# A change to a kernel

A Trainium2 kernel in raw Bass. Each change is traced through the code before it is run; then its result is given, and at the end why.

## The inputs

From the reference program:

~~~python
kernel_name = 'mk_audio_tower_d2_tok_audfeat1024_r4_10583d'
~~~

The reference program's inputs, by name, type and shape:

~~~text
x: float32 [64, 64, 256]
L0_tok_W1: float32 [1024, 256]
L0_tok_b1: float32 [256]
L0_tok_W2: float32 [256, 256]
L0_tok_b2: float32 [256]
L0_attn_w_q: float32 [256, 256]
L0_attn_w_k: float32 [256, 256]
L0_attn_w_v: float32 [256, 256]
L0_attn_w_o: float32 [256, 256]
L0_ffn_w_gate: float32 [256, 8]
L0_ffn_w_expert: float32 [256, 256]
L0_ffn_b_expert: float32 [256]
L1_attn_phazor_real: float32 [256]
L1_attn_phazor_imag: float32 [256]
L1_attn_phazor_init_real: float32 [256]
L1_attn_phazor_init_imag: float32 [256]
L1_attn_last_conv_real: float32 [256]
L1_attn_last_conv_imag: float32 [256]
L1_ffn_Wg: float32 [256, 8]
L1_ffn_W1: float32 [8, 256, 512]
L1_ffn_W2: float32 [8, 256, 512]
L1_ffn_W3: float32 [8, 512, 256]
~~~

## The kernel

This version passes the check below. Parts that the changes do not touch are left out, as marked.

~~~python
from contextlib import ExitStack
import concourse.bass as bass
from concourse import mybir
F32 = mybir.dt.float32
BF16 = mybir.dt.bfloat16
I32 = mybir.dt.int32
ALU = mybir.AluOpType
ACT = mybir.ActivationFunctionType
AX = mybir.AxisListType.X
def audio_tower_kernel(
    nc, x, W1, b1, W2, b2, w_q, w_k, w_v, w_o, w_gate, w_expert, b_expert,
    ph_re, ph_im, pi_re, pi_im, lc_re, lc_im, Wg, M1, M2, M3, out,
):
    P = 128
    B, V, T_IN = x.shape
    DM = W1.shape[1]
    CH = DM // P
    STRIDE = 8
    L = T_IN // STRIDE
    NTOK = B * L
    TILES = NTOK // P
    TS = 4
    STEPS = TILES // TS
    SB = B // STEPS
    SN = TS * P
    BT = P // L
# ... lines 27 to 46 left out
    assert L == 32 and BT == TS and HD == 16 and STEPS == 4 and SLOTS % 2 == 1 and FULL % 2 == 1
# ... lines 48 to 52 left out
    with ExitStack() as ctx:
# ... lines 54 to 90 left out
        H = sb("H", [P, TILES, DM])
# ... lines 92 to 111 left out
        VX_W = BT * TS * NH * VW
# ... lines 113 to 118 left out
        Vx = part(M1s, 0, BT * TS * NH * VW).rearrange("p (b t h n) -> p b t h n", b=BT, t=TS, h=NH)
# ... lines 120 to 190 left out
        psum = ctx.enter_context(nc.psum_tensor("psum", [P, 8, 512], F32))
        bank = [psum[:, i, :] for i in range(8)]
# ... lines 193 to 208 left out
        v_chain, v_ask, v_batch_in, v_xq_rows, v_batch_att, v_oq_rows = (
            sem(n) for n in "v_chain v_ask v_batch_in v_xq_rows v_batch_att v_oq_rows".split())
# ... lines 211 to 221 left out
        p_abs_sum, p_ternaryT, p_layer1, p_layer2, p_batch_in, p_xqT = (
            sem(n) for n in "p_abs_sum p_ternaryT p_layer1 p_layer2 p_batch_in p_xqT".split())
# ... lines 224 to 231 left out
        a_norm3, a_norm4, a_ternaryT, a_pad, a_hidden, a_xqT = (
            sem(n) for n in "a_norm3 a_norm4 a_ternaryT a_pad a_hidden a_xqT".split())
# ... lines 234 to 245 left out
        def done(slot, lag):
            return max(0, min(STEPS, slot - lag + 1))
        def together_of(i):
            return i - (D_LAG - B_LAG) + 1
        def step_of(slot, lag):
            i = slot - lag
            return i if 0 <= i < STEPS else None
        LAGS = range(6)
# ... lines 254 to 256 left out
        def _(sp):
# ... lines 258 to 283 left out
            for i in range(STEPS):
                sp.wait_ge(a_qkv, TS * (i + 1))
                if i > 0:
                    sp.wait_ge(p_values, BT * i)
                for b in range(BT):
# ... lines 289 to 298 left out
            sp.wait_ge(p_values, BT * STEPS)
            sp.wait_ge(p_layer2, TS * STEPS)
            sp.dma_start(M1s[:], M1.rearrange("e (c p) h -> p e c h", p=P)).then_inc(d_moe, 16)
            for i in range(STEPS):
# ... lines 303 to 305 left out
                sp.dma_start(acc_tiles[:, TS * i:TS * (i + 1), :], H[:, TS * i:TS * (i + 1), :]).then_inc(d_acc[i], 16)
# ... lines 307 to 312 left out
        def _(pool):
# ... lines 314 to 330 left out
            gp.affine_select(out=bm, in_=bm, compare_op=ALU.is_ge, fill=0.0, base=0,
                             pattern=[[-L, BT], [0, L]], channel_multiplier=1).then_inc(g_const, 1)
            pool.wait_ge(g_const, 17)
            gp.affine_select(out=bm, in_=bm, compare_op=ALU.is_ge, fill=0.0, base=L - 1,
                             pattern=[[L, BT], [0, L]], channel_multiplier=-1).then_inc(g_const, 1)
# ... lines 336 to 366 left out
            for slot in range(SLOTS_OF_STEPS):
                iA, iB, iC, iD, iN, iS = (step_of(slot, lag) for lag in LAGS)
                if iA == 0:
# ... lines 370 to 378 left out
                if iD is not None:
# ... lines 380 to 385 left out
                if iN is not None:
                    wait(pool, a_norm3, TS * iN)
# ... lines 388 to 390 left out
                if iD is not None:
# ... lines 392 to 465 left out
        def _(act):
            a = nc.scalar
            def pad(i):
                act.wait_ge((d_x0, d_x1)[i % 2], 32 * (i // 2 + 1))
                a.activation(xin[64:128, i % 2, :, T_IN - STRIDE:T_IN],
                             xin[64:128, i % 2, :, T_IN - STRIDE - 1:T_IN - STRIDE].to_broadcast([64, SB, STRIDE]),
                             ACT.Copy).then_inc(a_pad, 1)
            def sort_x(i):
                act.wait_ge(a_pad, i + 1)
                if i == 0:
                    for r in range(RH):
                        a.activation(xr[:, 0, r], xin_r[:, 0, r], ACT.Copy).then_inc(a_plane, 1)
                    return
                wait(act, p_layer1, CH * (i - 1))
                a.activation(xr[:, i % 2, 0:RH], xin_r[:, i % 2, 0:RH], ACT.Copy).then_inc(a_sorted, 1)
            for n, v in enumerate((ph_re, ph_im, pi_re, pi_im, lc_re, lc_im)):
                act.dma_start(vec[:, n, :], v.rearrange("(c p) -> p c", p=P),
                              allow_slow_non_contiguous=True).then_inc(d_vec, 16)
            act.dma_start(b1c[:], b1.rearrange("(c p) -> p c", p=P), allow_slow_non_contiguous=True).then_inc(d_b, 16)
            act.dma_start(biases[:, 0, :], b2.partition_broadcast(P)).then_inc(d_b, 16)
            act.dma_start(biases[:, 1, :], b_expert.partition_broadcast(P)).then_inc(d_b, 16)
            pad(0)
            sort_x(0)
            act.wait_ge(v_exp, 1)
            a.activation(sv[:, 4, :], sv[:, 5, :], ACT.Exp, scale=-1.0).then_inc(a_decay, 1)
            act.wait_ge(d_b, 48)
            def exps(i, batches):
                for b in batches:
                    act.wait_ge(v_less_max, BT * i + b + 1)
                    a.activation(Eb[:, b % 2], Eb[:, b % 2], ACT.Exp).then_inc(a_exp, 1)
            def gate_exp(i):
                act.wait_ge(v_gate_in, i + 1)
                a.activation(r0[:, 3], r0[:, 2], ACT.Exp).then_inc(a_gate, 1)
            def norm(S, i, rows, ready, signal):
                act.wait_ge(ready, i + 1)
                for t in range(TS):
                    a.activation(rows[:, t, :], H[:, TS * i + t, :], ACT.Identity, bias=S["am"][:, t:t + 1],
                                 scale=S["rstd"][:, t:t + 1]).then_inc(signal, 1)
            def att_columns(i):
                act.wait_ge(p_oqT, i + 1)
                wait(act, p_proj, TS * i)
                a.activation(oqT[:].rearrange("p c n -> p (c n)"), bank[3].bitcast(BF16), ACT.Copy).then_inc(a_oqT, 1)
            def norm2_columns(i):
                act.wait_ge(p_norm2T, i + 1)
                a.activation(xT.rearrange("p c n -> p (c n)"), banks(0), ACT.Copy).then_inc(a_norm2T, 1)
            def expert_rows(i):
                wait(act, v_ffn_added, i)
                for t in range(TS):
                    act.wait_ge(p_expert, TS * i + t + 1)
                    a.activation(EO[:, t, :], bank[6 + t % 2][:, 0:DE], ACT.Copy).then_inc(a_expert, 1)
            for slot in range(SLOTS_OF_STEPS):
                iA, iB, iC, iD, iN, iS = (step_of(slot, lag) for lag in LAGS)
                together = iB is not None and iD is not None
                def hidden(c):
                    act.wait_ge(p_layer1, CH * iA + c + 1)
                    wait(act, p_layer2, TS * iA)
                    a.activation(h1T[:, c, :], bank[6 + c], ACT.Relu, bias=b1c[:, c:c + 1]).then_inc(a_hidden, 1)
                if iA is not None:
                    if iA + 1 < STEPS:
                        pad(iA + 1)
                    hidden(0)
                    if iA == 0:
                        hidden(1)
                    if iA + 1 < STEPS:
                        sort_x(iA + 1)
                if iN is not None:
                    gate_exp(iN)
                if together:
                    act.wait_ge(v_norm1_in, together_of(iB))
                    wait(act, p_expert, TS * done(slot - 1, D_LAG))
                    wait(act, v_xq_rows, iB)
                    for t in range(TS):
                        r = a.activation(x1[:, t, :], H[:, TS * iB + t, :], ACT.Identity, bias=nm1[:, t:t + 1],
                                         scale=SB1["rstd"][:, t:t + 1])
                    r.then_inc(a_norm1, 1)
                    act.wait_ge(v_att_scale, together_of(iB))
                    for t in range(TS):
                        r = a.activation(O[iD % 2][:, t, :], O[iD % 2][:, t, :], ACT.Copy, bias=MAGIC,
                                         scale=SD["s"][:, t:t + 1])
# ... lines 545 to 563 stand in the diff
                        a.activation(WT[:, c].rearrange("p w d -> p (w d)"), bank[4 + c].bitcast(BF16), ACT.Copy
                                     ).then_inc(a_ternaryT, 1)
                if iD is not None:
                    att_columns(iD)
                if iB is not None:
# ... lines 569 to 574 stand in the diff
                    wait(act, d_vp, 16 * BT * TS * iB)
                    if iB == 0:
                        act.wait_ge(g_const, 19)
                    for t in range(TS):
                        act.wait_ge(p_qkv, TS * iB + t + 1)
                        qk = bank[(3, 5)[t % 2]]
                        a.activation(qtok[:, t, :], qk[:, 0:DM], ACT.Copy, scale=SB1["sw"][:, 0, t:t + 1])
                        a.activation(ktok[:, 0, DM * t:DM * (t + 1)], qk[:, DM:2 * DM], ACT.Copy,
                                     scale=SB1["sw"][:, 1, t:t + 1])
# ... lines 584 to 590 stand in the diff
                    norm(SE, iN, N3, v_norm3_in, a_norm3)
                    act.wait_ge(p_norm3T, iN + 1)
                    wait(act, v_state_re, iN)
                    wait(act, g_input_im, iN)
                    a.activation(xT3, banks(0), ACT.Copy).then_inc(a_norm3T, 1)
                if iD is not None:
                    wait(act, v_xq_rows, done(slot, B_LAG))
                    norm2_columns(iD)
                if iD is not None:
                    if iD == 0:
                        act.wait_ge(d_zero, 16)
                    expert_rows(iD)
                if iB is not None:
                    act.wait_ge(v_qk, iB + 1)
                    kT = ktok[:, 1, :].rearrange("p (t n k) -> p t n k", t=TS, n=DBLK)
                    for h in range(2):
                        r = a.activation(KT[:, :, :, 32 * h:32 * (h + 1)], kT, ACT.Copy, scale=head_mask[:, h:h + 1])
                    r.then_inc(a_k_masked, 1)
            def norm4_columns(i):
                act.wait_ge(p_norm4T, i + 1)
                wait(act, p_logits, i)
                a.activation(x4T[i].rearrange("p c n -> p (c n)"), banks(0), ACT.Copy).then_inc(a_norm4T, 1)
            def table_rows(n):
                act.wait_ge(v_hot, n + 1)
                a.activation(tables[n][:, :, :, 1, :], in_slot[n], ACT.Copy, scale=row_p[:, 0:1]).then_inc(a_part, 1)
            def gap_exp(n, ts):
                act.wait_ge(v_logit_gap, n)
                a.activation(rs[:, 4, ts], rs[:, 3, ts], ACT.Exp).then_inc(a_pair_gate, 1)
            gate_exp(2)
            act.wait_ge(v_probsT, BT * STEPS)
            norm(SR, 0, X4[0], v_norm4_in, a_norm4)
            act.wait_ge(d_vp, 16 * BT * TS * STEPS)
            norm4_columns(0)
            att_columns(STEPS - 1)
            act.wait_ge(p_values, BT * STEPS)
            norm(SR, 1, X4[1], v_norm4_in, a_norm4)
            norm4_columns(1)
            act.wait_ge(p_scores, BT * STEPS)
            norm(SE, 2, N3_of[2], v_norm3_in, a_norm3)
            act.wait_ge(p_norm3T, 3)
            act.wait_ge(v_state_re, 2)
            act.wait_ge(g_input_im, 2)
            a.activation(xT3, banks(4), ACT.Copy).then_inc(a_norm3T, 1)
            norm2_columns(STEPS - 1)
            gap_exp(1, slice(0, EARLY))
            expert_rows(STEPS - 1)
            table_rows(0)
            gate_exp(3)
            a.activation(silu_ready[:], row_p[:], ACT.Silu)
            def last_norm3():
                act.wait_ge(d_xs[0], 16)
                norm(SE, 3, N3_of[3], v_norm3_in, a_norm3)
            def last_norm3_columns():
                act.wait_ge(p_norm3T, STEPS)
                act.wait_ge(v_columns_read, 1)
                for c in range(CH):
                    r = a.activation(xT3[:, SN * c:SN * (c + 1)], bank[(1, 7)[c]], ACT.Copy)
                r.then_inc(a_norm3T, 1)
            def late_norm4(i):
                wait(act, p_logits, i)
                norm(SR, i, X4[i], v_norm4_in, a_norm4)
            def late_norm4_columns(i):
                act.wait_ge(p_norm4T, i + 1)
                act.wait_ge(p_logits, i)
                for c in range(CH):
                    r = a.activation(x4T[i][:, c, :], bank[(1, 7)[c]], ACT.Copy)
                r.then_inc(a_norm4T, 1)
            def slot_rows(j, u):
                act.wait_ge(p_slotT, j + 1)
                a.activation(xrT[:, u].rearrange("p c n -> p (c n)"), bank[0][:, 0:DM], ACT.Copy).then_inc(a_slotT, 1)
            def slot_silu(j, u):
                act.wait_ge(p_up_h, j + 1)
                a.activation(sil[:, u, :], bank[2], ACT.Silu).then_inc(a_silu, 1)
            def slot_act(j, u):
                act.wait_ge(p_actT, j + 1)
                a.activation(actT[:, u].rearrange("p c n -> p (c n)"), bank[4 + u], ACT.Copy).then_inc(a_actT, 1)
            def slot_out(j):
                act.wait_ge(p_down, j + 1)
                if j == 0:
# ... lines 670 to 709 left out
        def _(dve):
# ... lines 711 to 723 left out
            def sort_x(i):
                dve.wait_ge(a_pad, i + 1)
                if i == 0:
                    for r in range(RH, STRIDE):
                        v.tensor_copy(xr[:, 0, r], xin_r[:, 0, r]).then_inc(v_plane, 1)
                    return
                wait(dve, p_layer1, CH * (i - 1))
                v.tensor_copy(xr[:, i % 2, RH:STRIDE], xin_r[:, i % 2, RH:STRIDE]).then_inc(v_sorted, 1)
            sort_x(0)
# ... lines 733 to 793 left out
            def ssm_tables():
                answered()
                ln(v.memset(CT[:, :, 0:1], 1.0))
                ln(v.memset(ST[:, :, 0:1], 0.0))
                ln(v.tensor_tensor(CT[:, :, 1:2], one(t[12]), one(t[3]), ALU.mult))
                ln(v.tensor_tensor(ST[:, :, 1:2], one(t[13]), one(t[3]), ALU.mult))
                own()
                n = 1
                while n < L:
                    cn = CT[:, :, n:n + 1].to_broadcast([P, CH, n])
                    sn = ST[:, :, n:n + 1].to_broadcast([P, CH, n])
                    q = [tmpT[:, k, :, 0:n] for k in range(4)]
                    ln(v.tensor_tensor(q[0], CT[:, :, 1:n + 1], cn, ALU.mult))
                    ln(v.tensor_tensor(q[1], ST[:, :, 1:n + 1], sn, ALU.mult))
                    ln(v.tensor_tensor(q[2], CT[:, :, 1:n + 1], sn, ALU.mult))
                    ln(v.tensor_tensor(q[3], ST[:, :, 1:n + 1], cn, ALU.mult))
                    own()
                    ln(v.tensor_tensor(CT[:, :, n + 1:2 * n + 1], q[0], q[1], ALU.subtract))
                    ln(v.tensor_tensor(ST[:, :, n + 1:2 * n + 1], q[2], q[3], ALU.add))
                    own()
                    n *= 2
                q = [tmpT[:, k] for k in range(4)]
                bc = lambda k: one(vec[:, k, :]).to_broadcast([P, CH, L])
                ln(v.tensor_tensor(q[0], CT[:, :, 0:L], bc(2), ALU.mult))
                ln(v.tensor_tensor(q[1], ST[:, :, 0:L], bc(3), ALU.mult))
                ln(v.tensor_tensor(q[2], CT[:, :, 0:L], bc(3), ALU.mult))
                ln(v.tensor_tensor(q[3], ST[:, :, 0:L], bc(2), ALU.mult))
                own()
                ln(v.tensor_tensor(Wr[:], q[0], q[1], ALU.add))
                ln(v.tensor_tensor(Wi[:], q[3], q[2], ALU.subtract))
                own()
                c1, s1 = CT[:, :, 1:2], ST[:, :, 1:2]
                ln(v.tensor_tensor(one(t[14]), one(vec[:, 4, :]), c1, ALU.mult))
                ln(v.tensor_tensor(one(t[15]), one(vec[:, 5, :]), s1, ALU.mult))
                ln(v.tensor_tensor(one(t[16]), one(vec[:, 4, :]), s1, ALU.mult))
                ln(v.tensor_tensor(one(t[17]), one(vec[:, 5, :]), c1, ALU.mult))
                own()
                ln(v.tensor_tensor(t[14], t[14], t[15], ALU.subtract))
                ln(v.tensor_tensor(t[16], t[16], t[17], ALU.add))
                own()
                dve.wait_ge(a_decay, 1)
                ln(v.tensor_tensor(t[18], t[14], t[4], ALU.mult))
                ln(v.scalar_tensor_tensor(t[19], t[16], -1.0, t[4], ALU.mult, ALU.mult))
# ... lines 837 to 862 left out
            def minus_max(i, b):
                m = mx[:, b % 2, :]
                s_ = bank[b % 2].rearrange("p (h k) -> p h k", k=32)
                dve.wait_ge(p_scores, BT * i + b + 1)
                ln(v.tensor_reduce(m, s_, AX, ALU.max))
                own()
                wait(dve, v_probsT, BT * i + b - 1)
                v.tensor_tensor(Eb[:, b % 2], s_, m.rearrange("p (h a) -> p h a", a=1).to_broadcast([P, NH, 32]),
                                ALU.subtract).then_inc(v_less_max, 1)
            def turn(i, b):
                dve.wait_ge(a_exp, BT * i + b + 1)
                wait(dve, p_values, BT * i + b - 1)
# ... lines 875 to 897 left out
            def expert_added(i, z):
# ... lines 899 to 911 left out
                for t_ in range(TS):
                    n = TS * i + t_
                    r = v.scalar_tensor_tensor(H[:, n, :], EO[:, t_, 0:DM], rg[:, 5, t_:t_ + 1], H[:, n, :],
# ... lines 915 to 917 left out
                norm_stats(SE, lambda t_: H[:, TS * i + t_, :])
# ... lines 919 to 951 left out
            def ssm_added(i, S, rows):
                dve.wait_ge(p_ssm_rows, i + 1)
                hh = H[:, TS * i:TS * (i + 1), :].rearrange("p t d -> p (t d)")
# ... lines 955 to 960 left out
                norm_stats(S, lambda t_: H[:, TS * i + t_, :])
# ... lines 962 to 988 left out
            def att_added(i):
                for t_ in range(TS):
                    dve.wait_ge(p_proj, TS * i + 2 * (t_ // 2) + 2)
                    hrow = H[:, TS * i + t_, :]
                    ln(v.scalar_tensor_tensor(hrow, bank[6 + t_ // 2][:, DM * (t_ % 2):DM * (t_ % 2 + 1)],
                                              SD["sw"][:, 0, t_:t_ + 1], hrow, ALU.mult, ALU.add))
                own()
                v.engine_nop().then_inc(v_att_added, 1)
                norm_stats(SD, lambda t_: H[:, TS * i + t_, :])
                ask_rstd(SD)
            def att_norm2(i):
                answered()
                for t_ in range(TS):
                    r = v.tensor_scalar(O[i % 2][:, t_, :], H[:, TS * i + t_, :], SD["mv"][:, t_, 0:1],
                                        SD["rstd"][:, t_:t_ + 1], ALU.subtract, ALU.mult)
                r.then_inc(v_norm2, 1)
            for slot in range(SLOTS_OF_STEPS):
                iA, iB, iC, iD, iN, iS = (step_of(slot, lag) for lag in LAGS)
                if iD is not None:
                    Oi = O[iD % 2]
                    att_stats(iD)
                if iB is not None:
                    i = iB
                    dve.wait_ge(a_embed, i + 1)
                    norm_stats(SB1, lambda t_: H[:, TS * i + t_, :])
                    ask_rstd(SB1)
                    def batch_var(later=0):
                        answered(later)
                        ln(v.tensor_tensor(SB1["bs"][:, 1, :], SB1["mv"][:, :, 1], SB1["rstd"][:], ALU.mult))
                        own()
                        v.tensor_tensor(SB1["bs"][:, 0, :], SB1["bs"][:, 1, :], SB1["rstd"][:], ALU.mult
                                        ).then_inc(v_batch_in, 1)
                if iN is not None:
                    if iN == 0:
                        dve.wait_ge(g_const, 24)
                    top_expert(iN)
                together = iB is not None and iD is not None
                if iD is not None:
                    att_center(iD)
                    if iB is not None:
                        batch_var(later=1)
                        v.scalar_tensor_tensor(nm1[:], SB1["mv"][:, :, 0], -1.0, SB1["rstd"][:], ALU.mult, ALU.mult
                                               ).then_inc(v_norm1_in, 1)
                    own()
                    scales(SD, Oi[:], [(3, 1.0)])
                    if together:
                        v.engine_nop().then_inc(v_att_scale, 1)
                    else:
                        att_quant(iD)
                elif iB is not None:
                    batch_var()
                if iC is not None:
                    minus_max(iC, 0)
                    minus_max(iC, 1)
                if iB is not None:
                    if not together:
                        mean, r_ = SB1["mv"][:, :, 0], SB1["rstd"]
                        for t_ in range(TS):
                            ln(v.tensor_scalar(x1[:, t_, :], H[:, TS * iB + t_, :], mean[:, t_:t_ + 1],
                                               r_[:, t_:t_ + 1], ALU.subtract, ALU.mult))
                    dve.wait_ge(p_batch_in, iB + 1)
                    ask(v.tensor_scalar(SB1["bve"][:], bank[2][:, 0:TS], EPS, None, ALU.add))
                    wait(dve, a_qkv, TS * iB)
                    if together:
                        dve.wait_ge(a_norm1, together_of(iB))
                    own()
                    scales(SB1, x1[:], [(0, HD ** -0.5), (1, 1.0), (2, 1.0)])
                    if not together:
                        for t_ in range(TS):
                            ln(v.tensor_scalar(x1[:, t_, :], x1[:, t_, :], SB1["s"][:, t_:t_ + 1], MAGIC,
                                               ALU.mult, ALU.add))
                        own()
                    v.engine_nop().then_inc(v_scales, 1)
                if together:
                    dve.wait_ge(a_att_quant, together_of(iB))
                    wait(dve, p_oqT, iD)
                    v.tensor_scalar(oq[:], Oi[:], MAGIC, 127.0, ALU.subtract, ALU.min).then_inc(v_oq_rows, 1)
                    dve.wait_ge(a_in_quant, together_of(iB))
# ... lines 1067 to 1076 stand in the diff
                    if iS == 0:
                        dve.wait_ge(a_k_masked, STEPS)
                        dve.wait_ge(g_decay, 1 + CH)
                    state_re(iS)
                if iC is not None:
                    turn(iC, 0)
# ... lines 1083 to 1088 stand in the diff
                if iD is not None:
                    att_added(iD)
                if iS is not None:
                    state_im(iS)
                if iC is not None:
                    turn(iC, 2)
                    turn(iC, 3)
                if iD is not None:
                    att_norm2(iD)
                if iB is not None:
                    dve.wait_ge(a_qkv, TS * (iB + 1))
                    wait(dve, p_scores, BT * iB)
                    wait(dve, a_k_masked, iB)
                    if iB == 0:
                        dve.wait_ge(p_ternaryT, CH)
                    v.transpose(QT[:].rearrange("p t n k -> p (t n k)"), qtok[:].rearrange("p t d -> p (t d)"))
                    v.transpose(ktok[:, 1, :], ktok[:, 0, :]).then_inc(v_qk, 1)
                if iC == STEPS - 1:
                    state_turn(0)
                    state_re(1)
                if iC is not None:
                    dve.wait_ge(p_values, BT * (iC + 1))
                    wait(dve, p_norm2T, iC - 1)
                    HB = NH // 4
                    rows = [bank[2 + k][:, 0:HB * TS * VW].rearrange("p (h t n) -> p h t n", h=HB, t=TS)
                            for k in range(4)]
                    recs = [rec[:, :, HB * k:HB * (k + 1)].rearrange("p t (h a) -> p h t a", a=1) for k in range(4)]
                    for k in range(4):
                        ln(v.reciprocal(recs[k], rows[k][:, :, :, HD:VW]))
                    own()
                    for k in range(4):
                        ln(v.tensor_tensor(O[iC % 2][:, :, HB * HD * k:HB * HD * (k + 1)].rearrange("p t (h d) -> p h t d", d=HD),
                                           rows[k][:, :, :, 0:HD], recs[k].to_broadcast([P, HB, TS, HD]), ALU.mult))
                    own()
                    v.engine_nop().then_inc(v_att_rows, 1)
            eb = lambda a_, n_: a_.rearrange("p (a e) -> p a e", a=1).to_broadcast([P, n_, E])
            kt = lambda a_, n_: a_.rearrange("p k (t a) -> p k t a", a=1).to_broadcast([P, 2, a_.shape[2], n_])
            place, slot_in, row_of = (slot_of[:, n] for n in range(3))
            count, F, F_end, F_off, F_at, F_lim = (tb[:, n, :] for n in range(6))
            blocks, used, rest, R_end, R_off, R_at, R_lim, left, W_lim, last_at, F_new, F_skip = (
                tb[:, n, :] for n in range(6, 18))
            def top_two(lo, n, z):
                ts = slice(lo, lo + n)
                here = lg[:, ts, :]
                ln(v.tensor_copy(here, z[:, 0:n * E].rearrange("p (t e) -> p t e", e=E)))
                own()
                best(here, rs[:, 0, ts], rs[:, 1, ts], ra[:, 0, ts], ra[:, 2, ts], ra[:, 3, ts])
                ln(v.scalar_tensor_tensor(ra[:, 4, ts], ra[:, 0, ts], -1e30, here, ALU.mult, ALU.add))
                own()
                best(ra[:, 4, ts], rs[:, 2, ts], rs[:, 1, ts], ra[:, 1, ts], ra[:, 2, ts], ra[:, 3, ts])
                v.tensor_tensor(mask2[:, ts, :], ra[:, 0, ts], ra[:, 1, ts], ALU.add).then_inc(v_mask2, 1)
                v.tensor_tensor(rs[:, 3, ts], rs[:, 2, ts], rs[:, 0, ts], ALU.subtract).then_inc(v_logit_gap, 1)
            def ranks(lo, n, z):
                ln(v.tensor_copy(ra[:, 7, lo:lo + n, :], z[:, 0:n * E].rearrange("p (t e) -> p t e", e=E)))
                own()
            def whole(out, counts, half):
                ln(v.tensor_scalar(out, counts, half, 1.0 / P, ALU.add, ALU.mult))
                own()
                ln(v.tensor_scalar(out, out, MAGIC, None, ALU.add))
                own()
                ln(v.tensor_scalar(out, out, MAGIC, None, ALU.subtract))
                own()
            def full_blocks(counts):
                whole(F, counts, -(P - 1) / 2)
                ln(v.tensor_tensor_scan(F_end, ones_e[:], F, 0.0, ALU.mult, ALU.add))
                ln(v.tensor_scalar(F_lim, F, float(P), None, ALU.mult))
                own()
                ln(v.tensor_tensor(F_off, F_end, F, ALU.subtract))
                own()
                ln(v.tensor_scalar(F_at, F_off, float(P), -1.0, ALU.mult, ALU.add))
                own()
            def used_blocks():
                ln(v.tensor_scalar(left, F_off, -1.0, float(FULL_EARLY), ALU.mult, ALU.add))
                own()
                ln(v.tensor_tensor(used, left, F, ALU.min))
                own()
                ln(v.tensor_scalar(used, used, 0.0, None, ALU.max))
                own()
                ln(v.tensor_scalar(R_lim, used, float(P), None, ALU.mult))
# ... lines 1168 to 1439 left out
        def _(pe):
            mm = nc.tensor.matmul
            tr = nc.tensor.transpose
            def layer1(i, slot, c):
# ... lines 1444 to 1448 left out
                wait(pe, a_expert, TS * done(slot - 1, D_LAG))
# ... lines 1450 to 1462 left out
            def layer2(i):
                pe.wait_ge(a_hidden, CH * (i + 1))
                if i == 0:
                    pe.wait_ge(d_w2, 16)
                    pe.wait_ge(v_biases, 1)
                for t in range(TS):
                    z = bank[6 + t // 2][:, DM * (t % 2):DM * (t % 2 + 1)]
                    for c in range(CH):
                        mm(z, h1T[:, c, P * t:P * (t + 1)], W2s[:, c, :], start=(c == 0), stop=False)
                    mm(z, ones_b[:], bias3[:, 0, :], start=False, stop=True).then_inc(p_layer2, 1)
            def scores(i, slot, batches):
                pe.wait_ge(a_k_masked, i + 1)
                wait(pe, a_norm2T, done(slot - 1, D_LAG))
                wait(pe, a_norm3T, done(slot - 1, N_LAG))
                for b in batches:
                    wait(pe, v_less_max, BT * i + b - 1)
                    for n in range(DBLK):
                        for t in range(TS):
                            last = mm(bank[b % 2][32 * t:32 * t + 32, 64 * n:64 * n + 64],
                                      QT[32 * b:32 * b + 32, t, n, :], KT[32 * b:32 * b + 32, t, n, :],
                                      start=True, stop=True)
                    last.then_inc(p_scores, 1)
            def values(i, slot, batches):
                pe.wait_ge(d_vp, 16 * BT * TS * (i + 1))
                wait(pe, a_qkv, TS * done(slot, B_LAG))
                pe.wait_ge(v_probsT, BT * i + batches[-1] + 1)
# ... lines 1489 to 1506 left out
                last.then_inc(p_norm3T, 1)
            def norm4_columns(i, z):
                for t in range(TS):
                    pe.wait_ge(a_norm4, TS * i + t + 1)
                    for c in range(CH):
                        last = tr(z[c][:, P * t:P * (t + 1)], X4[i][:, t, P * c:P * (c + 1)], ident[:])
                last.then_inc(p_norm4T, 1)
            def logits(i, z):
                pe.wait_ge(a_norm4T, i + 1)
                for t in range(TS):
                    for c in range(CH):
                        last = mm(z[:, E * t:E * (t + 1)], x4T[i][:, c, P * t:P * (t + 1)],
                                  Wgs[:, c, :], start=(c == 0), stop=(c == CH - 1))
                last.then_inc(p_logits, 1)
            def places0(i, to):
                pe.wait_ge(v_gate_in, i + 1)
                mk = mask_b[:]
                z = to[:, 0:TS * E].rearrange("p (t e) -> p t e", e=E)
                here = TS * i
                mm(z, tri_b[:], mk[:, here:here + TS, :], start=True, stop=False)
                for n in range(here):
                    mm(z, ones_b[:], mk[:, n:n + 1, :].to_broadcast([P, TS, E]), start=False, stop=False)
                for t in range(TS - 1):
                    last = mm(z[:, t + 1:TS, :], ones_b[:], mk[:, here + t:here + t + 1, :].to_broadcast([P, TS - 1 - t, E]),
                              start=False, stop=(t == TS - 2))
                last.then_inc(p_places, 1)
            def att_mean(i):
                pe.wait_ge(v_batch_att, i + 1)
                mm(bank[3][:, 0:2 * TS], batch_mean[:], SD["bs"][:].rearrange("p a t -> p (a t)"),
                   start=True, stop=True).then_inc(p_batch_att, 1)
            def att_columns(i):
                pe.wait_ge(v_oq_rows, i + 1)
                for c in range(CH):
                    for t in range(TS):
                        last = tr(bank[3].bitcast(BF16)[:, SN * c + P * t:SN * c + P * (t + 1)],
                                  oq[:, t, P * c:P * (c + 1)], ident_b[:])
                last.then_inc(p_oqT, 1)
            def att_proj(i):
                pe.wait_ge(a_oqT, i + 1)
                for t in range(TS):
                    for c in range(CH):
                        last = mm(bank[6 + t // 2][:, DM * (t % 2):DM * (t % 2 + 1)], oqT[:, c, P * t:P * (t + 1)],
                                  WT[:, c, 3, :], start=(c == 0), stop=(c == CH - 1))
                    last.then_inc(p_proj, 1)
            def norm2_columns(i):
                pe.wait_ge(v_norm2, i + 1)
                for c in range(CH):
                    for t in range(TS):
                        last = tr(bank[c][:, P * t:P * (t + 1)], O[i % 2][:, t, P * c:P * (c + 1)], ident[:])
                last.then_inc(p_norm2T, 1)
            def expert_rows(i):
                pe.wait_ge(a_norm2T, i + 1)
                pe.wait_ge(v_att_added, i + 1)
                for t in range(TS):
                    wait(pe, a_expert, TS * i + t - 1)
                    z = bank[6 + t % 2]
                    mm(z[:, 0:DE], xT[:, 0, P * t:P * (t + 1)], WE[:, 0, :], start=True, stop=False)
                    mm(z[:, 0:DM], ones_b[:], bias3[:, 1, :], start=False, stop=False)
                    mm(z[:, 0:DE], xT[:, 1, P * t:P * (t + 1)], WE[:, 1, :], start=False, stop=True
                       ).then_inc(p_expert, 1)
            for slot in range(SLOTS_OF_STEPS):
                iA, iB, iC, iD, iN, iS = (step_of(slot, lag) for lag in LAGS)
                if iA is not None:
                    layer1(iA, slot, 0)
                if iA == 0:
                    pe.wait_ge(g_const, 19)
                    pe.wait_ge(v_abs_sum, 1)
                    mm(bank[2][:, 0:4], ones[:], wsum[:], start=True, stop=True).then_inc(p_abs_sum, 1)
                if iD is not None:
                    pe.wait_ge(v_att_rows, done(slot - 1, C_LAG))
                    att_mean(iD)
                if iN is not None:
                    places0(iN, bank[6])
                if iB is not None:
                    pe.wait_ge(v_batch_in, iB + 1)
                    wait(pe, v_att_rows, done(slot - 1, C_LAG))
                    mm(bank[2][:, 0:TS], batch_mean[:], SB1["bs"][:, 0, :], start=True, stop=True).then_inc(p_batch_in, 1)
                if iC is not None:
# ... lines 1585 to 1590 stand in the diff
                    for c in range(CH):
                        for w in range(4):
                            for o in range(CH):
# ... lines 1594 to 1601 stand in the diff
                    pe.wait_ge(v_xq_rows, iB + 1)
                    for c in range(CH):
                        for t in range(TS):
# ... lines 1605 to 1610 stand in the diff
                    wait(pe, v_kept, done(slot, N_LAG))
                    att_proj(iD)
                if iB is not None:
                    if iB == 0:
                        pe.wait_ge(a_ternaryT, CH)
                    pe.wait_ge(a_xqT, iB + 1)
                    wait(pe, a_oqT, done(slot, D_LAG))
                    pe.wait_ge(v_xq_rows, iB + 1)
                    for t in range(TS):
                        wait(pe, a_qkv, TS * iB + t - 1)
                        for c in range(CH):
                            mm(bank[(3, 5)[t % 2]], xqT[:, c, P * t:P * (t + 1)],
                               WT[:, c, 0:2, :].rearrange("p w d -> p (w d)"), start=(c == 0), stop=(c == CH - 1))
                        for c in range(CH):
# ... lines 1625 to 1630 stand in the diff
                    wait(pe, v_less_max, BT * done(slot, C_LAG))
                    wait(pe, a_norm2T, done(slot - 1, D_LAG))
                    norm3_columns(iN, bank[0:2])
                if iC is not None:
                    values(iC, slot, range(2, BT))
                if iD is not None:
                    wait(pe, v_less_max, BT * done(slot, C_LAG))
                    wait(pe, a_norm3T, done(slot, N_LAG))
                    norm2_columns(iD)
                if iD is not None:
                    if iD == 0:
                        pe.wait_ge(d_we, 48)
                    expert_rows(iD)
            def places2(n, lo, hi, counted, z):
                pe.wait_ge(v_mask2, n + 1)
                w = hi - lo + counted
                zt = z[:, 0:w * E].rearrange("p (t e) -> p t e", e=E)
                mm(zt, tri_b[:], mask2[:, lo:lo + w, :], start=True, stop=False)
                for t in range(lo + w - 1):
                    here = max(t + 1, lo)
                    last = mm(zt[:, here - lo:w, :], ones_b[:], mask2[:, t:t + 1, :].to_broadcast([P, lo + w - here, E]),
                              start=False, stop=(t == lo + w - 2))
                last.then_inc(p_places2, 1)
            def slot_tables(n, tiles, width, z):
                pe.wait_ge(a_part, n + 1)
                pe.wait_ge(v_tile, n + 1)
                for t in range(tiles):
                    pe.wait_ge(v_row, t // TS + 1)
                    for k in range(2):
                        last = mm(z[:, 0:2 * width], in_row[t // TS][:, k, t % TS, :],
                                  tables[n][:, k, t].rearrange("p w a -> p (w a)"),
                                  start=(t == 0 and k == 0), stop=(t == tiles - 1 and k == 1))
                last.then_inc(p_table, 1)
            def gate_columns(n, tiles, width, z):
                pe.wait_ge(v_gate_table, n + 1)
                for t in range(tiles):
                    for k in range(2):
                        last = mm(z[:, 0:3 * width], in_row[t // TS][:, k, t % TS, :],
                                  gate_table[n][:, k, t].rearrange("p w a -> p (w a)"),
                                  start=(t == 0 and k == 0), stop=(t == tiles - 1 and k == 1))
                last.then_inc(p_gate_table, 1)
            last = STEPS - 1
            pe.wait_ge(v_att_rows, STEPS)
            state_rows(0, bank[4:6])
            att_mean(last)
            pe.wait_ge(a_expert, TS * last)
            places0(2, bank[6])
            pe.wait_ge(v_ssm_added, 1)
            state_rows(1, bank[4:6])
            pe.wait_ge(a_norm3T, 2)
            pe.wait_ge(a_norm2T, last)
            norm4_columns(0, bank[0:2])
            logits(0, bank[2])
            att_columns(last)
            norm4_columns(1, bank[0:2])
            pe.wait_ge(v_kept, 3)
            att_proj(last)
            logits(1, bank[2][:, E * TS:])
            pe.wait_ge(v_ssm_added, 2)
            norm3_columns(2, bank[4:6])
            norm2_columns(last)
            places2(0, 0, EARLY, 1, bank[2])
            expert_rows(last)
            slot_tables(0, EARLY, FULL_EARLY, bank[3])
            pe.wait_ge(a_norm2T, STEPS)
            pe.wait_ge(a_norm3T, 3)
            pe.wait_ge(v_slot_expert, 1)
            pe.wait_ge(d_moe, 32)
            pe.wait_ge(d_m3, 16)
            slot_in = (d_fetch0, d_fetch1)
            def slot_rows(j, u, loads):
                pe.wait_ge(slot_in[u], loads)
                if isinstance(j, int) and j == 0:
                    pe.wait_ge(a_norm4T, 2)
                else:
                    pe.wait_ge(a_slotT, j)
                for c in range(CH):
                    last = tr(bank[0][:, P * c:P * (c + 1)], xrow[:, u, P * c:P * (c + 1)], ident[:])
                last.then_inc(p_slotT, 1)
# ... lines 1710 to 1822 left out
~~~

## The check

Each version is built for the chip and then run in the instruction-level simulator with its race detector on. The run must end, and the outputs must be finite and agree with the reference within bounds. A version can fail by a data race, a semaphore race, a deadlock, NaN or inf, wrong values, a read of memory that it has not written, or a refusal by the build. The simulator fills memory that was never written with NaN and refuses most reads of bytes that still belong to an earlier tile.

## Change 1, to the kernel above

~~~diff
--- before.py
+++ after.py
@@ -545,19 +545,22 @@
                     r.then_inc(a_att_quant, 1)
                 if iC is not None:
                     exps(iC, range(0, 2))
-                if iA is not None and iA > 0:
-                    hidden(1)
                 if together:
                     act.wait_ge(v_scales, iB + 1)
                     for t in range(TS):
                         r = a.activation(x1[:, t, :], x1[:, t, :], ACT.Copy, bias=MAGIC, scale=SB1["s"][:, t:t + 1])
                     r.then_inc(a_in_quant, 1)
-                if iA is not None:
+                if iA is not None and iA > 0:
+                    hidden(1)
+                def embed(i):
                     for k in range(2):
-                        act.wait_ge(p_layer2, TS * iA + 2 * (k + 1))
-                        r = a.activation(H[:, TS * iA + 2 * k:TS * iA + 2 * k + 2, :].rearrange("p t d -> p (t d)"),
+                        act.wait_ge(p_layer2, TS * i + 2 * (k + 1))
+                        r = a.activation(H[:, TS * i + 2 * k:TS * i + 2 * k + 2, :].rearrange("p t d -> p (t d)"),
                                          bank[6 + k], ACT.Copy)
                     r.then_inc(a_embed, 1)
+                layer2_last = iB is not None and iD is None
+                if iA is not None and not layer2_last:
+                    embed(iA)
                 if iA == 0:
                     for c in range(CH):
                         act.wait_ge(p_ternaryT, c + 1)
@@ -569,6 +572,8 @@
                     act.wait_ge(p_xqT, iB + 1)
                     wait(act, p_qkv, TS * iB)
                     a.activation(xqT[:].rearrange("p c n -> p (c n)"), bank[4].bitcast(BF16), ACT.Copy).then_inc(a_xqT, 1)
+                if iC is not None and iN is None:
+                    exps(iC, range(2, BT))
                 if iB is not None:
                     act.wait_ge(v_scales, iB + 1)
                     wait(act, v_qk, iB)
@@ -584,7 +589,9 @@
                         a.activation(vtok[:, t, :, 0:HD],
                                      bank[(2, 4)[t % 2]][:, 0:DM].rearrange("p (h d) -> p h d", d=HD),
                                      ACT.Copy, scale=SB1["sw"][:, 2, t:t + 1]).then_inc(a_qkv, 1)
-                if iC is not None:
+                if iA is not None and layer2_last:
+                    embed(iA)
+                if iC is not None and iN is not None:
                     exps(iC, range(2, BT))
                 if iN is not None:
                     wait(act, p_norm3T, iN)
@@ -1067,10 +1074,6 @@
                 if iB is not None:
                     wait(dve, p_xqT, iB)
                     v.tensor_scalar(xq[:], x1[:], MAGIC, 127.0, ALU.subtract, ALU.min).then_inc(v_xq_rows, 1)
-                if iA is not None and iA + 1 < STEPS:
-                    sort_x(iA + 1)
-                if iB == 0:
-                    ssm_tables()
                 if iN is not None:
                     expert_added(iN, bank[6])
                 if iS is not None:
@@ -1083,6 +1086,10 @@
                     turn(iC, 1)
                     minus_max(iC, 2)
                     minus_max(iC, 3)
+                if iA is not None and iA + 1 < STEPS:
+                    sort_x(iA + 1)
+                if iB == 0:
+                    ssm_tables()
                 if iN is not None:
                     answered()
                     minus_mean(SE, v_norm3_in)
@@ -1585,6 +1592,10 @@
                     scores(iC, slot, range(0, 2))
                 if iA is not None:
                     layer1(iA, slot, 1)
+                layer2_last = iB is not None and iD is None
+                if iC is not None:
+                    scores(iC, slot, range(2, BT))
+                if iA == 0:
                     layer2(iA)
                 if iA == 0:
                     pe.wait_ge(v_ternary, 1)
@@ -1594,8 +1605,6 @@
                                 last = tr(bank[4 + c].bitcast(BF16)[:, DM * w + P * o:DM * w + P * (o + 1)],
                                           wter[:, w, o, P * c:P * (c + 1)], ident_b[:])
                         last.then_inc(p_ternaryT, 1)
-                if iC is not None:
-                    scores(iC, slot, range(2, BT))
                 if iD is not None:
                     att_columns(iD)
                 if iB is not None:
@@ -1605,6 +1614,8 @@
                             last = tr(bank[4].bitcast(BF16)[:, SN * c + P * t:SN * c + P * (t + 1)],
                                       xq[:, t, P * c:P * (c + 1)], ident_b[:])
                     last.then_inc(p_xqT, 1)
+                if iA is not None and iA > 0 and not layer2_last:
+                    layer2(iA)
                 if iD is not None:
                     wait(pe, a_embed, done(slot, A_LAG))
                     wait(pe, a_expert, TS * done(slot - 1, D_LAG))
@@ -1625,6 +1636,8 @@
                             last = mm(bank[(2, 4)[t % 2]][:, 0:DM], xqT[:, c, P * t:P * (t + 1)],
                                       WT[:, c, 2, :], start=(c == 0), stop=(c == CH - 1))
                         last.then_inc(p_qkv, 1)
+                if iA is not None and layer2_last:
+                    layer2(iA)
                 if iC is not None:
                     values(iC, slot, range(0, 2))
                 if iN is not None:
~~~

### Trace

**Step 1. Hunks in order.**
- ACT: `hidden(1)` for iA > 0 moves below the `a_in_quant` block. The copy of bank 6/7 into H becomes `embed(i)`; where `layer2_last` holds it runs after the QKV copies.
- ACT: `exps(iC, range(2, BT))` moves ahead of the QKV copies when iN is None (Eb, `v_less_max`, `a_exp`).
- ACT: `embed(iA)` is placed after `a_qkv`; the old `exps` place is kept for iN not None.
- DVE: `sort_x(iA + 1)` and `ssm_tables()` move below `turn`/`minus_max` (xr, CT, ST, tmpT).
- PE: `scores(iC, slot, range(2, BT))` moves ahead of `layer2`; `layer2` stays in place only for iA == 0.
- PE: for slots without `layer2_last`, `layer2(iA)` follows the xq transposes into bank 4; for `layer2_last` slots it follows the QKV matmuls. Banks 6 and 7, h1T, `a_hidden`, `p_layer2`.

**Step 2. Slots.** The lags are 0..5 for A, B, C, D, N, S. The tail handles D step 3 and `gate_exp(2)`, so the loop has six slots. Slot 0: A0. Slot 1: A1 B0. Slot 2: A2 B1 C0. Slot 3: A3 B2 C1 D0. Slot 4: B3 C2 D1 N0. Slot 5: C3 D2 N1 S0. `layer2_last` holds with iA in slots 1 and 2; slot 3 takes the middle place.

**Step 3. Does slot 1 deadlock?** ACT: `hidden(0)`, `sort_x(2)` (needs p_layer1 ≥ 2), `hidden(1)` (p_layer1 ≥ 4), xqT copy, QKV copies, `embed(1)` (p_layer2 ≥ 6, then 8). PE: layer1(1,0), batch mean, layer1(1,1), xq transposes, QKV, layer2(1) (a_hidden ≥ 4). Both `hidden` calls precede the xqT copy, so layer2(1) can start. No cycle.

**Step 4. Does slot 2 deadlock?** ACT waits in the moved exps for v_less_max ≥ 3 and 4. DVE's `minus_max(0, 2)` needs p_scores ≥ 3 and v_probsT ≥ 1; the probs follow `turn(0, 0)`, which needs a_exp ≥ 1 from the earlier exps. PE scores batches 2 and 3 wait v_less_max ≥ 1 and 2. Nothing there needs this slot's a_qkv. DVE then runs `sort_x(3)`, needing p_layer1 ≥ 4, met in slot 1. layer1(3, 0) is only in slot 3. This closes.

**Step 5. Slot 3.** PE issues the xq transposes before layer2(3), and they need v_xq_rows ≥ 3, hence a_in_quant. ACT now issues `a_in_quant` before `hidden(1)` and `embed(3)`, so the chain goes forward. `att_proj(0)` writes banks 6 and 7 after `wait(pe, a_embed, done(slot, A_LAG))`, done(3, 0) = 4. Ordered. ACT `att_columns(0)` follows embed(3), and att_proj waits a_oqT ≥ 1 later. No cycle.

**Step 6. H and h1T.** In slot 2 `norm_stats` reads H of step 1 after `dve.wait_ge(a_embed, 2)`. `hidden` rewrites h1T after `wait(act, p_layer2, TS * iA)`, 8 in slot 2, which covers layer2(1). Both survive.

**Step 7. Banks 6/7 across slots.** layer1(2, 0) writes bank 6 after embed(1) has read it. Lines 1444 to 1448 are left out. The passing slot 0 to slot 1 transition needs the same protection (embed(0) against layer1(1, 0)), but the exact wait is not visible, so no fault is asserted here.

**Step 8. DVE moves.** In slot 1 iC, iN and iS are all None, so `sort_x(2)` and `ssm_tables` keep their order there, including `answered()`. In slot 2 only `sort_x(3)` moves, and xr slot 1 is guarded by p_layer1 ≥ 4. Fine.

**Step 9. Which waits left with layer2?** It held `pe.wait_ge(a_hidden, CH * (i + 1))` ahead of the xq transposes. In old slot 1 this was a_hidden ≥ 4, reached only when ACT had completed slot 1's hidden(1). What older ACT work did that cover? In slot 0, after `embed(0)`, ACT runs for c = 0, 1: `act.wait_ge(p_ternaryT, c + 1)` and `a.activation(WT[:, c]..., bank[4 + c].bitcast(BF16), ...)` with `a_ternaryT`. So ACT reads bank 4 at c = 0, and ACT is in order: hidden(1) of slot 1 follows that read.

In slot 1 PE writes bank 4: `tr(bank[4].bitcast(BF16)[:, SN * c + P * t:...], xq[...])`, over all 128 partitions. It is now preceded only by `pe.wait_ge(v_xq_rows, iB + 1)`, value 1.

**Step 10. Does another chain order that read before the write?**
- The direct wait `pe.wait_ge(a_ternaryT, CH)` comes after the transposes, before QKV. Too late.
- v_xq_rows = 1 comes from DVE after `a_embed` ≥ 1 (ACT increments it before the ternary copies), p_batch_in ≥ 1 and an answered rstd. `wait(dve, a_qkv, 0)` and `wait(dve, p_xqT, 0)` ask nothing. DVE's wait on `p_ternaryT` is at `v_qk`, later, and it names PE's write rather than ACT's read.
- The batch-mean matmul waits v_batch_in ≥ 1, again from a_embed.
- layer1(1, c) needs sorted x of step 1. ACT made its planes of that in slot 0 before embed(0), and DVE made the rest. An a_embed wait in it would also predate the copies.
- `scores` does not run in slot 1.
- Pool lines 370 to 378 and parts of layer1 are left out; nothing printed makes them wait on a_ternaryT.

So on the printed lines nothing orders ACT's read of bank 4 (weights, c = 0) with PE's transposes into bank 4. The Trainium skill's PSUM page says TensorE writing and ScalarE reading one bank and quadrant at once is a collision, and its rule is to semaphore-guard PSUM by bank × quadrant. Timing may well make the read finish early, since DVE has statistics and quantisation to do, but that is no order.

**Step 11. Similar loss in slots 2 and 3.** Slot 2 transposes write bank 4 after v_xq_rows ≥ 2. DVE waited a_qkv ≥ 4 before it, covering ACT's bank 4 reads at odd t of step 0. Slot 3 has a_qkv ≥ 8 likewise, and v_att_rows for values in banks 2 to 5 is waited before the batch mean. Only slot 1 is exposed.

**Step 12. Weighing.** No cycle appears, values would likely be right by timing, and no new operand is illegal. The one open access is PE's xq transpose into bank 4 in slot 1 against ACT's c = 0 ternary copy. The forecast is that the race detector reports it, with the left-out lines the remaining chance of a pass.

Verdict before the run: it fails with a data race (chance of passing: 27 in 100).

### Result

The version failed with a data race.

~~~text
PsumBankConflict: PSUM bank conflict (core 0): PE WRITE(psum) and the earlier Activation READ(psum) both use PSUM bank 4, partitions 0-31, and nothing orders them: the earlier instruction is Activation instruction #21 and engine PE is only synchronized with Activation instructions through #20.
Prior Instruction I-679 : ACT Activation wait:S[p_ternaryT]>=1 out=[dt.bfloat16@WT_set:[[2048, 128], [1, 1024]]] in=[dt.bfloat16@psum_set+4096:[[8192, 128], [1, 1024]], 0, 1, 0] func=ActivationFunctionType.Copy  update:S[a_ternaryT]++1
Current Instruction I-2984 :  PE Matmult wait:S[v_xq_rows]>=1 out=[dt.bfloat16@psum_set+4096:[[8192, 128], [1, 128]]] in=[dt.bfloat16@ident_b_set:[[128, 128], [1, 128]], dt.bfloat16@xq_set:[[1024, 128], [1, 128]]] start_tensor_calc=True stop_tensor_calc=True is_transpose=True tile_size=(128, 128) tile_position=(0, 0) 
~~~

## Trying a fix

Steps 9 and 10 found this fault. Activation #21 is the c = 0 ternary copy out of bank 4 in slot 0, and I-2984 is the first xq transpose of slot 1. PE knows Activation only through #20. A wait on `a_ternaryT` must precede the transposes; the existing one stands after them.

~~~diff
--- before.py
+++ after.py
@@ -1609,4 +1609,6 @@
                     att_columns(iD)
                 if iB is not None:
+                    if iB == 0:
+                        pe.wait_ge(a_ternaryT, CH)
                     pe.wait_ge(v_xq_rows, iB + 1)
                     for c in range(CH):
@@ -1623,6 +1625,4 @@
                     att_proj(iD)
                 if iB is not None:
-                    if iB == 0:
-                        pe.wait_ge(a_ternaryT, CH)
                     pe.wait_ge(a_xqT, iB + 1)
                     wait(pe, a_oqT, done(slot, D_LAG))
~~~

With `a_ternaryT` at CH, both ternary copies have finished before PE touches bank 4, and the later QKV matmuls keep the same protection in queue order. The copies belong to slot 0 and need only PE's slot 0 transposes, so the earlier wait closes no cycle. Later slots reach bank 4 behind `a_qkv`. The remaining risk is another order that the moved `layer2` wait on `a_hidden` supplied to left-out lines, hidden so far by this stop. Chance of passing: 82 in 100.

The patched version passed the check.

The pass confirms that the moved wait orders the pair; the patched version was not run on a chip. It cures the fault and keeps the change, giving up overlap of the transposes with the c = 1 copy. "must precede the transposes" is too strict: `a_hidden` >= 4 there would also serve. The copies do not "need only PE's slot 0 transposes": they also follow `embed(0)`, which needs `layer2(0)`, earlier on PE. No further place shows.

## Why change 1 failed

The rule is that a TensorE write and a ScalarE read of one PSUM bank and quadrant need an order even where their data are unrelated. It comes from the Trainium skill's PSUM page, by which an overlap raises `PSUM_COLLISION` and the read can return wrong data, so on a chip the run could end with an error or with wrong weights in `WT`. Before the change `layer2(1)` stood ahead of the transposes, and its `a_hidden` >= 4 lies behind both WT copies in ACT's queue.

The trace in hindsight. The forecast was right. Step 9 decided it by listing the wait that left with `layer2`; step 10 then tested the other chains and found only `a_embed` >= 1 behind `v_xq_rows`. Step 7 says that layer1(2, 0) writes bank 6 "after embed(1) has read it" and then admits that the wait is in left-out lines, so it rests on them. Step 10's doubt about Pool and unseen layer1 lines is settled: nothing there ordered this pair. The patched version keeps the rest of the change and passes, which supports steps 3 to 6 and 8 in the simulator. Step 12's "values would likely be right by timing" is a guess that no run tested.

To carry over. When a block is moved later on an engine's queue, list the waits it carried and check which older reads and writes of other engines they covered for the instructions it used to precede, down to one-time setup reads of a shared PSUM bank.
